# A change to a kernel

A Trainium2 kernel in raw Bass. Each change is traced through the code before it is run; then its result is given, and at the end why.

## The inputs

From the reference program:

~~~python
kernel_name = 'mk_conv_preact_d1_conv_nchw64_r2_aed84a'
~~~

The reference program's inputs, by name, type and shape:

~~~text
x: float32 [8, 32, 64, 64]
L0_conv_deconv_w: float32 [4, 32, 32, 3, 3]
L0_conv_deconv_b: float32 [4, 32]
L0_conv_off_w: float32 [4, 18, 32, 3, 3]
L0_conv_off_b: float32 [4, 18]
L0_conv_dcn_w: float32 [4, 32, 32, 3, 3]
L0_conv_dcn_b: float32 [4, 32]
L0_conv_fin_off_w: float32 [18, 64, 3, 3]
L0_conv_fin_off_b: float32 [18]
L0_conv_fin_dcn_w: float32 [32, 64, 3, 3]
L0_conv_fin_dcn_b: float32 [32]
~~~

## The kernel

This version passes the check below. Parts that the changes do not touch are left out, as marked.

~~~python
import concourse.bass as bass
import numpy as np
from concourse import mybir
from contextlib import ExitStack
ACT = mybir.ActivationFunctionType
ALU = mybir.AluOpType
AX = mybir.AxisListType
F32 = mybir.dt.float32
BF16 = mybir.dt.bfloat16
I32 = mybir.dt.int32
LAYERS = 4
GROUPS = 2
IMG = 4
CH = 32
SIDE = 64
TAPS = 9
PIX = SIDE * SIDE
XP = SIDE + 2
XSIZE = XP * XP
MARGIN = 6
HP = SIDE + 2 * MARGIN
HSIZE = HP * HP
BLK = 4
# ... lines 24 to 32 stand in the diff
    def __init__(self, kind, sources):
        self.kind, self.sources = kind, sources
        self.tiles = 1 if kind == 0 else 2
        self.margin = 3 if kind == 0 else MARGIN
        self.win = BLK + 2 * self.margin
        self.rows = self.win // self.tiles
        self.npos = self.rows * self.win
        self.cols = 32 if kind == 0 else 16
        self.px = BLK * self.cols
        self.chunks = PIX // self.px
        self.blocks = self.cols // BLK
# ... lines 44 to 63 left out
        self.slot = {use: n for n, use in enumerate(order)}
        self.after = {}
        for n in range(len(self.parts)):
            self.after.setdefault(min(2 + n, ngr - 3), []).append(n)
def build(nc, t):
    ctx = ExitStack()
    with ctx:
        def sb(name, shape, dt=F32):
# ... lines 72 to 77 stand in the diff
        A = sb("A", [128, 2, 36 * BIG])
        VT = sb("VT", [128, 16, 128])
        WIN = sb("WIN", [128, 4 * 256])
        AXY = sb("AXY", [128, 2, 3 * 512])
# ... lines 82 to 106 stand in the diff
        weights_loaded = sem("weights_loaded")
        x_loaded = [sem(f"x_loaded{g}") for g in range(GROUPS)]
        gn_step = sem("gn_step")
        gn_done = sem("gn_done")
        gn_root = sem("gn_root")
# ... lines 112 to 118 stand in the diff
        off_free = sem("off_free")
# ... lines 120 to 125 stand in the diff
        win_full = sem("win_full")
        ring_full = sem("ring_full")
        ring_free = sem("ring_free")
        clamp_done = sem("clamp_done")
        hats_full = sem("hats_full")
        smp_full = sem("smp_full")
# ... lines 132 to 138 stand in the diff
        def x_view(group, row, col, rows, cols):
            start = group * XSIZE + row * XP + col
            return X[:, bass.ds(start, rows * XP)].rearrange("p (r c) -> p r c", c=XP)[:, :, 0:cols]
        def h_view(source, row, col, rows, cols):
            start = source * HSIZE + (row + MARGIN) * HP + col + MARGIN
            return H[:, bass.ds(start, rows * HP)].rearrange("p (r c) -> p r c", c=HP)[:, :, 0:cols]
# ... lines 145 to 155 left out
        def wait_alone(eng, semaphore, value):
            eng.wait_ge(semaphore, value)
            eng.sem_inc(passed, 1)
# ... lines 159 to 179 left out
        def sampling(eng, bar_count, final, body, fallback, clears=False):
            barrier(eng, bar_count)
            kind = eng.value_load(FLAG[0:1, 0:1], min_val=0, max_val=2)
            sources = 2 if final else 1
# ... lines 184 to 198 left out
        def turns(sh):
            n = 2
            ngr = len(sh.groups)
            T = dict(window=0, transpose=1, keep=2)
# ... lines 203 to 214 left out
        def turn_base(T, c, p=None):
            per_chunk = WINDOWS * T["n"] + 5
            return c * per_chunk + (2 if p is None else 2 + p * T["n"]) + 1
        block = ctx.enter_context(nc.Block())
        @block.sync
        def _(sp):
            for g in range(GROUPS):
# ... lines 222 to 227 stand in the diff
                sp.wait_ge(gn_done, g + 1)
# ... lines 229 to 265 stand in the diff
                    if first:
                        stage(sh, 0, 0)
                        stage(sh, 1, 1)
                    elif not last:
                        sp.wait_ge(ring_full, (c - 1) * sh.uses + coord_last + 1)
                        stage(sh, c + 1, 1 - par)
                chunk_loop(sp, sh, body, lambda c: None)
            def fallback(sh):
                T = turns(sh)
# ... lines 275 to 282 stand in the diff
                                 gn_store[bass.ds(group, 1)].rearrange("a p (r c) -> p (a r) c", c=SIDE)).then_inc(final_loaded, 16)
                    sp.wait_ge(copied, 1)
# ... lines 285 to 298 stand in the diff
            else:
                wait_alone(eng, weights_loaded, 16 * N_LOADS * (layer + 1))
        @block.tensor
        def _(pe):
# ... lines 303 to 339 stand in the diff
            def sample(sh, source, first, par, tile_of):
                for w in range(4):
                    out = PS[:, w // 2, 144 * (w % 2):144 * (w % 2) + 144]
                    for n in range(sh.tiles):
                        a = A[0:sh.npos, par, n * 36 * sh.px:(n + 1) * 36 * sh.px].rearrange(
                            "p (k y x) -> p k y x", k=36, y=BLK)
                        for img in range(IMG):
                            q = slice(CH * img, CH * (img + 1))
                            mm = nc.tensor.matmul(
# ... lines 349 to 353 left out
            def deform(sh, slot):
                for s in range(sh.sources):
                    for k in range(TAPS):
                        rhs = smp_px(s, 0, sh.blocks).rearrange("p (w k a) -> p w k a", k=TAPS, a=BPIX)[:, :, k, :]
                        mm = nc.tensor.matmul(P[slot][:, 0, 0:sh.px], CW[:, s, 128 * k:128 * (k + 1)], rhs,
                                              start=s == 0 and k == 0, stop=s == sh.sources - 1 and k == TAPS - 1)
                return mm
            def transpose(sh, slot, i, n, column):
                return nc.tensor.transpose(P[slot][0:sh.npos, column // 4, 128 * (column % 4):128 * (column % 4) + 128],
                                           win_view(sh, i)[:, n * sh.npos:(n + 1) * sh.npos], IDENT[:, :])
            def body_of(sh):
                tile_of = lambda s, w, n: (s * sh.blocks + w) * sh.tiles + n
                def use(c, name, j=0):
                    n = sh.slot[name, j]
                    pe.wait_ge(ring_free, c * sh.uses + n + 1)
                    return n % 2
                def part(c, n, par):
                    pe.wait_ge(hats_full, (c + 1) * len(sh.groups))
# ... lines 372 to 378 stand in the diff
                            pe.wait_ge(smp_free, c * len(sh.parts) + 1)
                            slot = use(c, "deform")
                            deform(sh, slot).then_inc(ring_full, 1)
                        elif first and ("deform", 0) == sh.order[sh.slot["coord", j] - 1]:
# ... lines 383 to 389 stand in the diff
                    for j in range(sh.jobs):
                        pe.wait_ge(win_full, c * sh.jobs + j + 1)
                        slot = use(c, "window", j)
                        for i in range(4):
                            ws = i + (4 * (j % 2) if sh.kind == 0 else 0)
                            for n in range(sh.tiles):
                                mm = transpose(sh, slot, ws, n, i * sh.tiles + n)
                        mm.then_inc(ring_full, 1)
                def tail(c):
# ... lines 399 to 402 left out
                    deform(sh, 0).then_inc(ring_full, 1)
                chunk_loop(pe, sh, body, tail)
            def fallback(sh):
                T = turns(sh)
                def chunk(c, par):
                    coord_half[0] = par
                    with pe.Fori(0, WINDOWS) as p:
                        base = turn_base(T, c, p)
                        pe.wait_ge(turn, base + T["transpose"])
                        for s in range(sh.sources):
                            for n in range(sh.tiles):
                                mm = transpose(sh, 0, s, n, s * sh.tiles + n)
# ... lines 415 to 421 stand in the diff
                    pe.wait_ge(turn, turn_base(T, c, WINDOWS))
                    deform_sum(sh).then_inc(turn, 1)
                def deform_sum(sh):
                    for s in range(sh.sources):
                        for k in range(TAPS):
                            rhs = smp_px(s, 4, 4).rearrange("p (w k a) -> p w k a", k=TAPS, a=BPIX)[:, :, k, :]
                            mm = nc.tensor.matmul(P[0][:, 0, 0:sh.px], CW[:, s, 128 * k:128 * (k + 1)], rhs,
                                                  start=s == 0 and k == 0, stop=s == sh.sources - 1 and k == TAPS - 1)
                    return mm
                with pe.Fori(0, sh.chunks // 2) as pair:
                    chunk(2 * pair, 0)
                    chunk(2 * pair + 1, 1)
# ... lines 434 to 440 stand in the diff
                offset_conv(2 if final else 1)
                sampling(pe, bar_count, final, body_of, fallback)
            each_step(pe, layer_start, step)
# ... lines 444 to 450 stand in the diff
            def raster(sh, slot):
                return P[slot][:, 0, 0:sh.px].rearrange("p (w y x) -> p y w x", w=sh.blocks, y=BLK)
            def tmp_view(sh):
                return TMP[:, 0:sh.px].rearrange("p (y w x) -> p y w x", y=BLK, w=sh.blocks)
            def body_of(sh, final):
                ngr = len(sh.groups)
                def out_act(c, slot):
                    act.wait_ge(res_done, c + 1)
                    nc.scalar.activation(tmp_view(sh), raster(sh, slot), ACT.Identity if final else ACT.Relu,
                                         bias=BIAS[:, 1:2]).then_inc(ring_free, 1)
# ... lines 461 to 465 left out
                def body(c, par, first, last):
                    for j in range(ngr):
                        if ("deform", 0) == sh.order[sh.slot["coord", j] - 1]:
                            n = sh.slot["deform", 0]
                            act.wait_ge(ring_full, c * sh.uses + n + 1)
# ... lines 471 to 475 left out
                        act.wait_ge(ring_full, c * sh.uses + n + 1)
# ... lines 477 to 486 left out
                    for j in range(sh.jobs):
                        n = sh.slot["window", j]
                        act.wait_ge(ring_full, c * sh.uses + n + 1)
                        count = 4 * sh.tiles
                        vt = VT[0:sh.npos, j * count:(j + 1) * count, :]
                        src = P[n % 2][0:sh.npos, 0:sh.tiles, :].rearrange("p a (b c) -> p (a b) c", c=128)
                        nc.scalar.activation(vt, src, ACT.Copy).then_inc(ring_free, 1)
                def tail(c):
                    for n in range(len(sh.parts)):
                        read_part(c - 1, n)
                    act.wait_ge(ring_full, c * sh.uses + 1)
                    out_act(c - 1, 0)
                chunk_loop(act, sh, body, tail)
            def fallback_of(sh, final):
                T = turns(sh)
                with act.Fori(0, sh.chunks) as c:
                    with act.Fori(0, WINDOWS) as p:
                        base = turn_base(T, c, p)
                        wait_alone(act, turn, base + T["keep"])
                        count = sh.sources * sh.tiles
                        nc.scalar.activation(VT[:, 0:count, :], P[0][:, 0, 0:128 * count].rearrange(
                            "p (a b) -> p a b", b=128), ACT.Copy).then_inc(turn, 1)
                        for j in range(len(sh.groups)):
                            wait_alone(act, turn, base + T["abs", j])
# ... lines 511 to 519 stand in the diff
                                                 ACT.Copy).then_inc(turn, 1)
                    wait_alone(act, turn, turn_base(T, c, WINDOWS) + 1)
                    nc.scalar.activation(tmp_view(sh), raster(sh, 0), ACT.Identity if final else ACT.Relu,
# ... lines 523 to 531 stand in the diff
            each_step(act, layer_start, step)
# ... lines 533 to 544 stand in the diff
                    last = nc.vector.bn_stats(stats[:, i, :], A[:, g, 512 * i:512 * (i + 1)])
                last.then_inc(gn_step, 1)
                dve.wait_ge(gn_step, done + 1)
                nc.vector.bn_aggr(MX[:, 4 * g:4 * g + 2], stats).then_inc(gn_step, 1)
                dve.wait_ge(gn_step, done + 2)
                nc.vector.tensor_scalar_add(MX[:, 4 * g + 1:4 * g + 2], MX[:, 4 * g + 1:4 * g + 2], EPS).then_inc(gn_step, 1)
                dve.wait_ge(gn_root, g + 1)
                nc.vector.reciprocal(MX[:, 4 * g + 3:4 * g + 4], MX[:, 4 * g + 2:4 * g + 3]).then_inc(gn_step, 1)
                dve.wait_ge(gn_step, done + 4)
# ... lines 554 to 575 stand in the diff
                a = A[0:sh.npos, par, 0:sh.tiles * 36 * sh.px].rearrange("p (n a) -> p n a", n=sh.tiles)
                a = a[:, :, sh.starts[j] * sh.px:sh.starts[j] * sh.px + size]
                hx = buf[:, sh.tiles:sh.tiles + 1, 0:size]
                if sh.tiles > 1:
                    hx = hx.broadcast_to([sh.npos, sh.tiles, size])
                return nc.vector.tensor_tensor(a, buf[:, 0:sh.tiles, 0:size], hx, ALU.mult)
            def body_of(sh, layer, group, final):
                ngr = len(sh.groups)
                def body(c, par, first, last):
                    for j in range(ngr):
                        size = sh.groups[j] * sh.px
                        n = sh.slot["coord", j]
                        if not first and ("deform", 0) == sh.order[n - 1]:
                            dve.wait_ge(ring_free, c * sh.uses + n - 1 + 3)
                            residual(sh, layer, group, c - 1, final).then_inc(res_done, 1)
# ... lines 591 to 593 left out
                        nc.vector.tensor_scalar(buf[:, :, 0:size], buf[:, :, 0:size], 1.0, 1.0, ALU.min,
                                                ALU.subtract).then_inc(clamp_done, 1)
# ... lines 596 to 598 left out
                        product(sh, j, buf, par).then_inc(hats_full, 1)
                def tail(c):
                    dve.wait_ge(ring_free, c * sh.uses + 3)
                    residual(sh, layer, group, c - 1, final).then_inc(res_done, 1)
                chunk_loop(dve, sh, body, tail)
            def fallback_of(sh, layer, group, final):
                T = turns(sh)
                with dve.Fori(0, sh.chunks) as c:
                    dve.wait_ge(turn, turn_base(T, c) - 1)
                    for s in range(sh.sources):
                        mm = nc.vector.memset(smp_px(s, 4, 4), 0.0)
                    mm.then_inc(turn, 1)
                    with dve.Fori(0, WINDOWS) as p:
                        base = turn_base(T, c, p)
                        for j in range(len(sh.groups)):
                            size = sh.groups[j] * sh.px
                            buf = AXY[:, 0, 0:3 * sh.bank].rearrange("p (n a) -> p n a", n=3)
                            dve.wait_ge(turn, base + T["clamp", j])
                            nc.vector.tensor_scalar(buf[:, :, 0:size], buf[:, :, 0:size], 1.0, 1.0, ALU.min,
                                                    ALU.subtract).then_inc(turn, 1)
                            dve.wait_ge(turn, base + T["product", j])
                            product(sh, j, buf, 0).then_inc(turn, 1)
                        for s in range(sh.sources):
                            dve.wait_ge(turn, base + T["add", s])
                            nc.vector.tensor_tensor(smp_px(s, 4, 4), smp_px(s, 4, 4), smp_px(s, 0, 4),
                                                    ALU.add).then_inc(turn, 1)
                    dve.wait_ge(turn, turn_base(T, c, WINDOWS) + 2)
                    residual(sh, layer, group, c, final).then_inc(turn, 1)
# ... lines 627 to 656 stand in the diff
        @block.gpsimd
        def _(pool):
            nc.gpsimd.memset(H[:, :], 0.0)
            def body_of(sh):
                def body(c, par, first, last):
                    row, col = place(sh, c)
                    for j in range(sh.jobs):
                        back = 2 if sh.kind == 0 else 1
                        if j >= back:
                            pool.wait_ge(ring_full, c * sh.uses + sh.slot["window", j - back] + 1)
                        elif not first:
                            pool.wait_ge(ring_full, (c - 1) * sh.uses + sh.slot["window", sh.jobs + j - back] + 1)
# ... lines 669 to 676 left out
            def fallback(sh):
                T = turns(sh)
                with pool.Fori(0, sh.chunks) as c:
                    with pool.Fori(0, WINDOWS) as p:
                        pool.wait_ge(turn, turn_base(T, c, p) + T["window"])
                        for s in range(sh.sources):
                            cp = nc.gpsimd.tensor_copy(win_view(sh, s).rearrange("p (r c) -> p r c", c=sh.win),
# ... lines 684 to 704 stand in the diff
def _tables():
    npos = {0: 100, 1: 128}
    sel = np.zeros((128, 5, TAPS, 128), np.float32)
# ... lines 708 to 771 stand in the diff
        v = np.ascontiguousarray(v)
        feed[f"{name}_dram"] = v
        t[name] = nc.dram_tensor(f"{name}_dram", v.shape, mybir.dt.from_np(v.dtype), kind="ExternalInput").ap()
    t["out"] = nc.dram_tensor("out_dram", a["x"].shape, F32, kind="ExternalOutput").ap()
    build(nc, t)
    return run_bass_kernel_spmd(nc, [feed], core_ids=[0]).results[0]["out_dram"]
~~~

## The check

Each version is built for the chip and then run in the instruction-level simulator with its race detector on. The run must end, and the outputs must be finite and agree with the reference within bounds. A version can fail by a data race, a semaphore race, a deadlock, NaN or inf, wrong values, a read of memory that it has not written, or a refusal by the build. The simulator fills memory that was never written with NaN and refuses most reads of bytes that still belong to an earlier tile. The race detector takes semaphore waits and drains, with what follows from them, as order. Queue order serves between TensorE's matmuls and transposes, except in the row-tile case below; on another engine it does not order a compute instruction's write after an earlier compute instruction's read, whatever the distance. It also counts as data races, when nothing orders them, two engines on one PSUM bank and 32-partition quadrant, reads included; two matmuls from different row tiles of one tiling mode into one bank and quadrant; and two Pool instructions in which different Q7 cores both read or both write the same 16 partitions, the cores being counted from each operand's start partition. A wait on an engine's compute instruction covers its earlier compute instructions. Most reads of SBUF or PSUM bytes last written under another tensor's name are refused, padding included.

## Change 1, to the kernel above

~~~diff
--- before.py
+++ after.py
@@ -24,9 +24,13 @@
 BPIX = BLK * BLK
 BIG = 128
 NBIG = PIX // BIG
-SPLIT_ROWS = 3 * TAPS
-MAIN_ROWS = SPLIT_ROWS + 2
-FULL_ROWS = MAIN_ROWS + 1
+PARTS = 3
+OFFS = 2 * TAPS * IMG
+SPLIT_ROWS = PARTS * TAPS
+ROW_ONE, ROW_PIXEL, ROW_BLOCK = SPLIT_ROWS, SPLIT_ROWS + 1, SPLIT_ROWS + 2
+CONV_ROWS = 8
+CONVS = SIDE // CONV_ROWS
+CONV_PX = CONV_ROWS * SIDE
 EPS = 1e-5
 BOUND0, BOUND1 = 2.0, 5.0
 class Shape:
@@ -72,6 +76,7 @@
             return ctx.enter_context(nc.sbuf_tensor(name, shape, dt))
         def sem(name):
             return ctx.enter_context(nc.semaphore(name))
+        off_store = nc.dram_tensor("off_store", (2, PARTS, TAPS, IMG, PIX), BF16)
         gn_store = nc.dram_tensor("gn_store", (GROUPS, 128, PIX), F32)
         X = sb("X", [128, GROUPS * XSIZE + 8])
         H = sb("H", [128, 2 * HSIZE + 64])
@@ -82,25 +87,21 @@
         SMP0 = sb("SMP0", [128, 8 * 144])
         DW = sb("DW", [128, TAPS * 128])
         TMP = sb("TMP", [128, BIG])
-        OYX = sb("OYX", [128, NBIG * 2 * BIG], BF16)
-        OC = sb("OC", [2 * CH, 2, IMG * BIG], BF16)
-        FOFF = VT[:, 0:4, :].rearrange("p a b -> p (a b)").rearrange("p (n a) -> p n a", n=2)
-        RES1 = VT[:, 4:6, :].rearrange("p a b -> p (a b)")
-        HI = VT[:, 6, :].bitcast(BF16)
-        MID = VT[:, 7, :].bitcast(BF16)
-        OW = sb("OW", [128, 2, 2, TAPS * 128])
+        OC = sb("OC", [128, 2, IMG * BIG], BF16)
+        FOFF = sb("FOFF", [OFFS, 2, CONV_PX])
+        REST = sb("REST", [OFFS, CONV_PX])
+        PART = sb("PART", [OFFS, 2, PARTS, CONV_PX], BF16)
+        OW = sb("OW", [128, 2, TAPS * OFFS])
         CW = sb("CW", [128, 2, TAPS * 128])
         SEL = sb("SEL", [128, 5, TAPS * 128], BF16)
-        BASE = sb("BASE", [128, 2, BIG])
-        BIAS = sb("BIAS", [128, 4])
-        CONST = sb("CONST", [128, 8 + 4 + 2 * 16])
-        MX = sb("MX", [128, NBIG + 8])
+        BIAS = sb("BIAS", [128, 3])
+        CONST = sb("CONST", [128, 9])
+        MX = sb("MX", [128, CONVS + 4])
         FLAG = sb("FLAG", [128, 1], I32)
         IDENT = sb("IDENT", [128, 128])
         SMP = [SMP0, DW]
         P = [ctx.enter_context(nc.psum_tensor(f"P{i}", [128, 3, 512], F32)) for i in range(2)]
         PS = ctx.enter_context(nc.psum_tensor("PS", [128, 2, 512], F32))
-        M1, M2, MDATA = CONST[:, 0:1], CONST[:, 1:2], CONST[:, 2:3]
         bar = sem("bar")
         passed = sem("passed")
         loaded = sem("loaded")
@@ -112,7 +113,6 @@
         gn_stored = sem("gn_stored")
         final_loaded = sem("final_loaded")
         out_stored = sem("out_stored")
-        base_built = sem("base_built")
         conv_full = sem("conv_full")
         conv_free = sem("conv_free")
         off_full = sem("off_full")
@@ -120,6 +120,7 @@
         max_done = sem("max_done")
         split_step = sem("split_step")
         split_done = sem("split_done")
+        parts_stored = [sem(f"parts_stored{i}") for i in range(2)]
         flag_step = sem("flag_step")
         copied = sem("copied")
         oc_full = [sem(f"oc_full{i}") for i in range(2)]
@@ -132,7 +133,8 @@
         smp_free = sem("smp_free")
         res_done = sem("res_done")
         turn = sem("turn")
-        stepwise = [conv_full, conv_free, off_full, off_free, max_done, split_step, split_done, flag_step, copied,
+        stepwise = [conv_full, conv_free, off_full, off_free, max_done, split_step, split_done, *parts_stored, flag_step,
+                    copied,
                     *oc_full, win_full, ring_full, ring_free, clamp_done, hats_full, smp_full, smp_free, res_done, turn]
         credit = [(conv_free, 2), (off_free, 2), (max_done, 2), (split_done, 2), (ring_free, 2), (smp_full, 1),
                   (smp_free, 1), (res_done, 1), (turn, 1)]
@@ -222,6 +224,7 @@
                 src = t["x"][IMG * g:IMG * (g + 1)].rearrange("b c h w -> (b c) (h w)")
                 sp.dma_start(A[:, g, 0:PIX], src).then_inc(x_loaded[g], 16)
             sp.dma_start(SEL[:, :, :].rearrange("p a b -> p (a b)"), t["sel"]).then_inc(loaded, 16)
+            sp.dma_start(OC[:, :, :].rearrange("p a b -> p (a b)"), t["coords"]).then_inc(loaded, 16)
             sp.dma_start(CONST[:, :], t["consts"]).then_inc(loaded, 16)
             sp.dma_start(IDENT[:, :], t["ident"]).then_inc(loaded, 16)
             for g in range(GROUPS):
@@ -229,37 +232,35 @@
                 sp.dma_start(gn_store[g].rearrange("p (r c) -> p r c", c=SIDE),
                              x_view(g, 1, 1, SIDE, SIDE)).then_inc(gn_stored, 16)
             sp.wait_ge(gn_stored, 32)
-            def pick(weights, layer):
-                return weights[bass.ds(layer, 1)].rearrange("a c k o -> (a c) k o")
             def layer_start(layer, final):
-                sp.dma_start(BASE[:, :, :].rearrange("p a b -> p (a b)"), t["basec"]).then_inc(weights_loaded, 16)
-                if not final:
-                    for i in range(IMG):
-                        q = slice(CH * i, CH * (i + 1))
-                        d = DW[q, :].rearrange("p (k o) -> p k o", k=TAPS)[:, :, q]
-                        sp.dma_start(d, pick(t["dc_w"], layer)).then_inc(weights_loaded, 16)
-                        for yx in range(2):
-                            d = OW[q, 0, yx, :].rearrange("p (k o) -> p k o", k=TAPS)[:, :, q]
-                            sp.dma_start(d, pick(t["off_w"][:, yx], layer)).then_inc(weights_loaded, 16)
-                        d = CW[q, 0, :].rearrange("p (k o) -> p k o", k=TAPS)[:, :, q]
-                        sp.dma_start(d, pick(t["dcn_w"], layer)).then_inc(weights_loaded, 16)
-                    sp.dma_start(BIAS[:, :], t["bias"][bass.ds(layer, 1)].rearrange("a p c -> (a p) c")).then_inc(weights_loaded, 16)
+                def load(dst, src):
+                    sp.dma_start(dst, src).then_inc(weights_loaded, 16)
+                def pick(name):
+                    return t[name][bass.ds(layer, 1)].rearrange("a p c -> (a p) c")
+                load(BIAS[:, :], pick("bias"))
+                if final:
+                    for s in range(2):
+                        load(OW[:, s, :], t["fin_off_w"][s])
+                        load(CW[:, s, :], t["fin_dcn_w"][s])
                 else:
-                    for i in range(IMG):
-                        q = slice(CH * i, CH * (i + 1))
-                        for s in range(2):
-                            for yx in range(2):
-                                d = OW[q, s, yx, :].rearrange("p (k o) -> p k o", k=TAPS)[:, :, q]
-                                sp.dma_start(d, t["fin_off_w"][s, yx]).then_inc(weights_loaded, 16)
-                            d = CW[q, s, :].rearrange("p (k o) -> p k o", k=TAPS)[:, :, q]
-                            sp.dma_start(d, t["fin_dcn_w"][s]).then_inc(weights_loaded, 16)
-                    sp.dma_start(BIAS[:, :], t["bias"][LAYERS]).then_inc(weights_loaded, 16)
+                    load(DW[:, :], pick("dc_w"))
+                    load(OW[:, 0, :], pick("off_w"))
+                    load(CW[:, 0, :], pick("dcn_w"))
+            def store_parts():
+                for i in range(CONVS):
+                    sp.wait_ge(split_done, i + 3)
+                    for yx in range(2):
+                        rows = slice(OFFS // 2 * yx, OFFS // 2 * (yx + 1))
+                        dst = off_store[yx].rearrange("s k i x -> (k i) s x")[:, :, CONV_PX * i:CONV_PX * (i + 1)]
+                        sp.dma_start(dst, PART[rows, i % 2, :, :]).then_inc(parts_stored[i % 2], 16)
+                for par in range(2):
+                    sp.wait_ge(parts_stored[par], 16 * 2 * CONVS // 2)
             def stage(sh, c, par):
-                at = (c if sh.kind == 0 else c // 2) * 2 * BIG
-                for img in range(IMG):
-                    for yx in range(2):
-                        sp.dma_start(OC[CH * yx:CH * (yx + 1), par, BIG * img:BIG * (img + 1)],
-                                     OYX[CH * img:CH * (img + 1), bass.ds(at + BIG * yx, BIG)]).then_inc(oc_full[par], 16)
+                at = (c if sh.kind == 0 else c // 2) * BIG
+                for yx in range(2):
+                    src = off_store[yx].rearrange("s k i x -> (s k) i x")[:, :, bass.ds(at, BIG)]
+                    dst = OC[CH * yx:CH * yx + SPLIT_ROWS, par, :].rearrange("p (i x) -> p i x", i=IMG)
+                    sp.dma_start(dst, src).then_inc(oc_full[par], 16)
             def body_of(sh):
                 coord_last = sh.slot["coord", len(sh.groups) - 1]
                 def body(c, par, first, last):
@@ -275,8 +276,15 @@
                 with sp.Fori(0, sh.chunks) as c:
                     sp.wait_ge(turn, turn_base(T, c) - 2)
                     stage(sh, c, 0)
-                    sp.wait_ge(oc_full[0], 16 * 2 * IMG * (c + 1))
+                    for yx in range(2):
+                        row = CH * yx + ROW_BLOCK
+                        sp.dma_start(OC[row:row + 1, 0, :],
+                                     t["blocks"][yx:yx + 1, bass.ds(c // 2 * IMG * BIG, IMG * BIG)]).then_inc(oc_full[0], 16)
+                    sp.wait_ge(oc_full[0], 16 * 4 * (c + 1))
                     sp.sem_inc(turn, 1)
+                wait_alone(sp, turn, turn_base(T, sh.chunks) - 2)
+                sp.dma_start(OC[:, :, :].rearrange("p a b -> p (a b)"), t["coords"]).then_inc(oc_full[0], 16)
+                sp.wait_ge(oc_full[0], 16 * (4 * sh.chunks + 1))
             def step(layer, group, bar_count, final):
                 if final:
                     sp.dma_start(h_view(1, 0, 0, SIDE, SIDE),
@@ -285,14 +293,15 @@
                     sp.dma_start(X[:, bass.ds(group * XSIZE, PIX)],
                                  t["x"][bass.ds(group * IMG, IMG)].rearrange("b c h w -> (b c) (h w)")).then_inc(final_loaded, 16)
                     wait_alone(sp, final_loaded, 32 * group + 32)
+                store_parts()
                 sampling(sp, bar_count, final, body_of, fallback)
                 if final:
                     sp.dma_start(t["out"][bass.ds(group * IMG, IMG)].rearrange("b c h w -> (b c) (h w)"),
                                  X[:, bass.ds(group * XSIZE, PIX)]).then_inc(out_stored, 16)
             each_step(sp, layer_start, step)
             sp.wait_ge(out_stored, 16 * GROUPS)
-        N_LOADS = IMG * 4 + 2
-        N_FINAL_LOADS = IMG * 6 + 2
+        N_LOADS = 4
+        N_FINAL_LOADS = 5
         def wait_weights(eng, layer, final):
             if final:
                 eng.wait_ge(weights_loaded, 16 * (LAYERS * N_LOADS + N_FINAL_LOADS))
@@ -303,37 +312,33 @@
             def layer_start(layer, final):
                 wait_weights(pe, layer, final)
             def first_conv(group):
-                for i in range(SIDE // 8):
+                for i in range(CONVS):
                     pe.wait_ge(conv_free, i + 1)
                     for k in range(TAPS):
                         mm = nc.tensor.matmul(P[0][:, i % 2, :], DW[:, 128 * k:128 * (k + 1)],
-                                              x_view(group, i * 8 + k // 3, k % 3, 8, SIDE),
+                                              x_view(group, i * CONV_ROWS + k // 3, k % 3, CONV_ROWS, SIDE),
                                               start=k == 0, stop=k == TAPS - 1)
                     mm.then_inc(conv_full, 1)
             def offset_conv(sources):
-                with pe.Fori(0, SIDE // BLK) as strip:
-                    for par in range(2):
-                        pe.wait_ge(off_free, 2 * strip + par + 1)
-                        for yx in range(2):
-                            for s in range(sources):
-                                for k in range(TAPS):
-                                    mm = nc.tensor.matmul(
-                                        P[1][:, par, BIG * yx:BIG * (yx + 1)], OW[:, s, yx, 128 * k:128 * (k + 1)],
-                                        h_view(s, strip * BLK + k // 3 - 1, 32 * par + k % 3 - 1, BLK, 32),
-                                        start=s == 0 and k == 0, stop=s == sources - 1 and k == TAPS - 1)
-                        mm.then_inc(off_full, 1)
-            def coord(sh, j, slot, par, rows):
+                for i in range(CONVS):
+                    pe.wait_ge(off_free, i + 1)
+                    for s in range(sources):
+                        for k in range(TAPS):
+                            mm = nc.tensor.matmul(P[1][0:OFFS, i % 2, :], OW[:, s, OFFS * k:OFFS * (k + 1)],
+                                                  h_view(s, i * CONV_ROWS + k // 3 - 1, k % 3 - 1, CONV_ROWS, SIDE),
+                                                  start=s == 0 and k == 0, stop=s == sources - 1 and k == TAPS - 1)
+                    mm.then_inc(off_full, 1)
+            def coord(sh, j, slot, par):
                 for i in range(sh.groups[j]):
                     img, tap = divmod(sh.starts[j] + i, TAPS)
                     for n in range(sh.tiles + 1):
                         yx = 1 if n == sh.tiles else 0
-                        q = CH * yx
                         table = n if sh.kind == 0 else 2 + n
-                        off = OC[q:q + rows, par, BIG * img:BIG * (img + 1)]
+                        off = OC[:, par, BIG * img:BIG * (img + 1)]
                         if sh.kind:
                             off = off.rearrange("p (r h c) -> p h r c", r=BLK, h=2)[:, coord_half[0]]
                         mm = nc.tensor.matmul(P[slot][0:sh.npos, n, i * sh.px:(i + 1) * sh.px],
-                                              SEL[q:q + rows, table, 128 * tap:128 * tap + sh.npos],
+                                              SEL[:, table, 128 * tap:128 * tap + sh.npos],
                                               off, start=True, stop=True)
                 return mm
             coord_half = [0]
@@ -372,7 +377,7 @@
                     pe.wait_ge(smp_free, c * len(sh.parts) + n + 1)
                     sample(sh, *sh.parts[n], par, tile_of).then_inc(smp_full, 1)
                 def body(c, par, first, last):
-                    pe.wait_ge(oc_full[par], 16 * 2 * IMG * (c // 2 + 1))
+                    pe.wait_ge(oc_full[par], 16 * 2 * (c // 2 + 1))
                     coord_half[0] = par
                     for j in range(len(sh.groups)):
                         if not first and ("deform", 0) == sh.order[sh.slot["coord", j] - 1]:
@@ -383,7 +388,7 @@
                             use(c, "deform")
                             pe.drain().then_inc(ring_full, 1)
                         slot = use(c, "coord", j)
-                        coord(sh, j, slot, par, MAIN_ROWS).then_inc(ring_full, 1)
+                        coord(sh, j, slot, par).then_inc(ring_full, 1)
                         if not first:
                             for n in sh.after.get(j, []):
                                 part(c - 1, n, 1 - par)
@@ -415,7 +420,7 @@
                         mm.then_inc(turn, 1)
                         for j in range(len(sh.groups)):
                             pe.wait_ge(turn, base + T["coord", j])
-                            coord(sh, j, 0, 0, FULL_ROWS).then_inc(turn, 1)
+                            coord(sh, j, 0, 0).then_inc(turn, 1)
                         for s in range(sh.sources):
                             pe.wait_ge(turn, base + T["sample", s])
                             sample(sh, s, 0, 0, lambda s, w, n: s * sh.tiles + n).then_inc(turn, 1)
@@ -434,7 +439,7 @@
             def step(layer, group, bar_count, final):
                 if not final:
                     first_conv(group)
-                    pe.wait_ge(conv_free, 8 + 2)
+                    pe.wait_ge(conv_free, CONVS + 2)
                 else:
                     pe.wait_ge(copied, 1)
                     wait_alone(pe, final_loaded, 32 * group + 32)
@@ -444,7 +449,7 @@
         @block.scalar
         def _(act):
             for g in range(GROUPS):
-                act.wait_ge(gn_step, 4 + 4 * g + 3)
+                act.wait_ge(gn_step, 1 + 4 * g + 3)
                 nc.scalar.activation(MX[:, 4 * g + 2:4 * g + 3], MX[:, 4 * g + 1:4 * g + 2], ACT.Sqrt).then_inc(gn_root, 1)
             def layer_start(layer, final):
                 wait_weights(act, layer, final)
@@ -511,9 +516,9 @@
                             size = sh.groups[j] * sh.px
                             buf = AXY[:, 0, 0:3 * sh.bank].rearrange("p (n a) -> p n a", n=3)
                             nc.scalar.activation(buf[:, 0:2, 0:size], P[0][:, 0:2, 0:size], ACT.Abs,
-                                                 bias=CONST[:, bass.ds(8 + p // 4, 1)])
+                                                 bias=CONST[:, bass.ds(LAYERS + 1 + p // 4, 1)])
                             nc.scalar.activation(buf[:, 2, 0:size], P[0][:, 2, 0:size], ACT.Abs,
-                                                 bias=CONST[:, bass.ds(8 + p % 4, 1)]).then_inc(turn, 1)
+                                                 bias=CONST[:, bass.ds(LAYERS + 1 + p % 4, 1)]).then_inc(turn, 1)
                         for s in range(sh.sources):
                             wait_alone(act, turn, base + T["read", s])
                             nc.scalar.activation(smp_px(s, 0, 4).rearrange("p (a b) -> p a b", a=2), PS[:, :, 0:288],
@@ -523,9 +528,9 @@
                                          bias=BIAS[:, 1:2]).then_inc(turn, 1)
             def step(layer, group, bar_count, final):
                 if not final:
-                    for i in range(SIDE // 8):
+                    for i in range(CONVS):
                         act.wait_ge(conv_full, i + 1)
-                        nc.scalar.activation(h_view(0, i * 8, 0, 8, SIDE),
+                        nc.scalar.activation(h_view(0, i * CONV_ROWS, 0, CONV_ROWS, SIDE),
                                              P[0][:, i % 2, :].rearrange("p (r c) -> p r c", c=SIDE), ACT.Relu,
                                              bias=BIAS[:, 0:1]).then_inc(conv_free, 1)
                 sampling(act, bar_count, final, lambda sh: body_of(sh, final), lambda sh: fallback_of(sh, final))
@@ -533,12 +538,9 @@
         @block.vector
         def _(dve):
             nc.vector.memset(X[:, :], 0.0).then_inc(gn_step, 1)
-            nc.vector.memset(DW[:, :], 0.0).then_inc(gn_step, 1)
-            nc.vector.memset(OW[:, :, :, :], 0.0).then_inc(gn_step, 1)
-            nc.vector.memset(CW[:, :, :], 0.0).then_inc(gn_step, 1)
             stats = AXY[:, 0, 0:48].rearrange("p (a b) -> p a b", b=6)
             for g in range(GROUPS):
-                done = 4 + 4 * g
+                done = 1 + 4 * g
                 dve.wait_ge(x_loaded[g], 16)
                 dve.wait_ge(gn_step, done)
                 for i in range(8):
@@ -554,22 +556,18 @@
                 nc.vector.tensor_scalar(x_view(g, 1, 1, SIDE, SIDE), A[:, g, 0:PIX].rearrange("p (r c) -> p r c", c=SIDE),
                                         MX[:, 4 * g:4 * g + 1], MX[:, 4 * g + 3:4 * g + 4], ALU.subtract,
                                         ALU.mult).then_inc(gn_done, 1)
-            dve.wait_ge(loaded, 48)
+            dve.wait_ge(loaded, 64)
             def layer_start(layer, final):
                 wait_weights(dve, layer, final)
-                for yx in range(2):
-                    nc.vector.tensor_scalar(BASE[:, yx, :], BASE[:, yx, :], BIAS[:, 2 + yx:3 + yx], None,
-                                            ALU.add).then_inc(base_built, 1)
-                wait_alone(dve, base_built, 2 * layer + 2)
             def residual(sh, layer, group, c, final):
                 row, col = place(sh, c)
                 tmp = TMP[:, 0:sh.px].rearrange("p (r c) -> p r c", r=BLK)
                 if final:
                     dst = out_view(group, row, col, sh.cols)
-                    flag = CONST[:, 7:8]
+                    flag = CONST[:, LAYERS:LAYERS + 1]
                 else:
                     dst = x_view(group, row + 1, col + 1, BLK, sh.cols)
-                    flag = CONST[:, bass.ds(3 + layer, 1)]
+                    flag = CONST[:, bass.ds(layer, 1)]
                 return nc.vector.scalar_tensor_tensor(dst, dst, flag, tmp, ALU.mult, ALU.add)
             def product(sh, j, buf, par):
                 size = sh.groups[j] * sh.px
@@ -627,30 +625,29 @@
             def step(layer, group, bar_count, final):
                 if final:
                     nc.vector.tensor_copy(h_view(0, 0, 0, SIDE, SIDE), x_view(group, 1, 1, SIDE, SIDE)).then_inc(copied, 1)
-                with dve.Fori(0, SIDE // BLK) as strip:
-                    for par in range(2):
-                        c = 2 * strip + par
-                        dve.wait_ge(off_full, c + 1)
-                        dve.wait_ge(split_done, c + 1)
-                        dve.wait_ge(max_done, c + 1)
-                        for yx in range(2):
-                            where = CONST[:, bass.ds(12 + strip, 1)] if yx == 0 else CONST[:, 28 + par:29 + par]
-                            fo = nc.vector.scalar_tensor_tensor(FOFF[:, par, BIG * yx:BIG * (yx + 1)],
-                                                                P[1][:, par, BIG * yx:BIG * (yx + 1)], where,
-                                                                BASE[:, yx, :], ALU.add, ALU.add)
-                        fo.then_inc(off_free, 1)
-                        dve.wait_ge(off_free, c + 3)
-                        nc.vector.tensor_reduce(MX[:, bass.ds(c, 1)], FOFF[:, par, :], AX.X, ALU.max,
-                                                apply_absolute_value=True).then_inc(max_done, 1)
-                dve.wait_ge(max_done, NBIG + 2)
-                nc.vector.tensor_reduce(MX[:, NBIG:NBIG + 1], MX[:, 0:NBIG], AX.X, ALU.max).then_inc(flag_step, 1)
+                nc.vector.memset(MX[:, :], 0.0).then_inc(flag_step, 1)
                 dve.wait_ge(flag_step, 1)
-                nc.vector.tensor_scalar(MX[:, NBIG + 1:NBIG + 2], MX[:, NBIG:NBIG + 1], MDATA, None, ALU.mult).then_inc(flag_step, 1)
+                for i in range(CONVS):
+                    dve.wait_ge(off_full, i + 1)
+                    dve.wait_ge(split_done, i + 1)
+                    dve.wait_ge(max_done, i + 1)
+                    for strip in range(CONV_ROWS // BLK):
+                        src = P[1][0:OFFS, i % 2, 2 * BIG * strip:2 * BIG * (strip + 1)]
+                        dst = FOFF[:, i % 2, 2 * BIG * strip:2 * BIG * (strip + 1)]
+                        fo = nc.vector.tensor_scalar(dst.rearrange("p (h r c) -> p r h c", h=2, r=BLK),
+                                                     src.rearrange("p (r h c) -> p r h c", h=2, r=BLK),
+                                                     BIAS[0:OFFS, 2:3], None, ALU.add)
+                    fo.then_inc(off_free, 1)
+                    dve.wait_ge(off_free, i + 3)
+                    nc.vector.tensor_reduce(MX[0:OFFS, i:i + 1], FOFF[:, i % 2, :], AX.X, ALU.max,
+                                            apply_absolute_value=True).then_inc(max_done, 1)
+                dve.wait_ge(max_done, CONVS + 2)
+                nc.vector.tensor_reduce(MX[:, CONVS:CONVS + 1], MX[:, 0:CONVS], AX.X, ALU.max).then_inc(flag_step, 1)
                 dve.wait_ge(flag_step, 3)
-                nc.vector.tensor_scalar(MX[:, NBIG + 3:NBIG + 4], MX[:, NBIG + 2:NBIG + 3], BOUND0, None, ALU.is_ge).then_inc(flag_step, 1)
-                nc.vector.tensor_scalar(MX[:, NBIG + 4:NBIG + 5], MX[:, NBIG + 2:NBIG + 3], BOUND1, None, ALU.is_ge).then_inc(flag_step, 1)
+                nc.vector.tensor_scalar(MX[:, CONVS + 2:CONVS + 3], MX[:, CONVS + 1:CONVS + 2], BOUND0, None, ALU.is_ge).then_inc(flag_step, 1)
+                nc.vector.tensor_scalar(MX[:, CONVS + 3:CONVS + 4], MX[:, CONVS + 1:CONVS + 2], BOUND1, None, ALU.is_ge).then_inc(flag_step, 1)
                 dve.wait_ge(flag_step, 5)
-                nc.vector.tensor_tensor(FLAG[:, :], MX[:, NBIG + 3:NBIG + 4], MX[:, NBIG + 4:NBIG + 5], ALU.add).then_inc(flag_step, 1)
+                nc.vector.tensor_tensor(FLAG[:, :], MX[:, CONVS + 2:CONVS + 3], MX[:, CONVS + 3:CONVS + 4], ALU.add).then_inc(flag_step, 1)
                 sampling(dve, bar_count, final, lambda sh: body_of(sh, layer, group, final),
                          lambda sh: fallback_of(sh, layer, group, final))
             each_step(dve, layer_start, step)
@@ -684,21 +681,21 @@
                                                        h_view(s, (p // 4) * 16, (p % 4) * 16, sh.win, sh.win))
                         cp.then_inc(turn, 1)
             def step(layer, group, bar_count, final):
-                with pool.Fori(0, SIDE // BLK) as strip:
-                    for par in range(2):
-                        c = 2 * strip + par
-                        wait_alone(pool, off_free, c + 3)
-                        nc.gpsimd.tensor_scalar(HI[:, :], FOFF[:, par, :], M1, None, ALU.mult).then_inc(split_step, 1)
-                        pool.wait_ge(split_step, 3 * c + 1)
-                        nc.gpsimd.tensor_tensor(RES1[:, :], FOFF[:, par, :], HI[:, :], ALU.subtract).then_inc(split_step, 1)
-                        wait_alone(pool, split_step, 3 * c + 2)
-                        nc.gpsimd.tensor_scalar(MID[:, :], RES1[:, :], M2, None, ALU.mult).then_inc(split_step, 1)
-                        pool.wait_ge(split_step, 3 * c + 3)
-                        nc.gpsimd.tensor_tensor(OYX[:, bass.ds(c * 2 * BIG, 2 * BIG)], RES1[:, :], MID[:, :],
-                                                ALU.subtract).then_inc(split_done, 1)
-                        pool.wait_ge(split_done, c + 3)
+                for i in range(CONVS):
+                    foff, part = FOFF[:, i % 2, :], PART[:, i % 2]
+                    pool.wait_ge(off_free, i + 3)
+                    if i >= 2:
+                        pool.wait_ge(parts_stored[i % 2], 16 * 2 * (i // 2))
+                    nc.gpsimd.tensor_copy(part[:, 0, :], foff).then_inc(split_step, 1)
+                    pool.wait_ge(split_step, 3 * i + 1)
+                    nc.gpsimd.tensor_tensor(REST[:, :], foff, part[:, 0, :], ALU.subtract).then_inc(split_step, 1)
+                    pool.wait_ge(split_step, 3 * i + 2)
+                    nc.gpsimd.tensor_copy(part[:, 1, :], REST[:, :]).then_inc(split_step, 1)
+                    pool.wait_ge(split_step, 3 * i + 3)
+                    nc.gpsimd.tensor_tensor(part[:, 2, :], REST[:, :], part[:, 1, :], ALU.subtract).then_inc(split_done, 1)
+                    pool.wait_ge(split_done, i + 3)
                 pool.wait_ge(flag_step, 2)
-                nc.gpsimd.partition_all_reduce(MX[:, NBIG + 2:NBIG + 3], MX[:, NBIG + 1:NBIG + 2], 128,
+                nc.gpsimd.partition_all_reduce(MX[:, CONVS + 1:CONVS + 2], MX[:, CONVS:CONVS + 1], 128,
                                                bass.bass_isa.ReduceOp.max).then_inc(flag_step, 1)
                 sampling(pool, bar_count, final, body_of, fallback, clears=True)
             each_step(pool, lambda layer, final: None, step, clears=True)
@@ -708,64 +705,66 @@
     tables = [(0, 0, 0), (0, 1, 0), (1, 0, 0), (1, 0, 1), (1, 1, 0)]
     for n, (kind, yx, tile) in enumerate(tables):
         win, rows, margin = (10, 10, 3) if kind == 0 else (16, 8, 6)
-        for q in range(0, 128, 32):
-            for k in range(TAPS):
-                for s in range(3):
-                    sel[q + s * TAPS + k, n, k, :] = 1.0
-                pos = np.arange(npos[kind])
-                at = pos % win if yx else pos // win + rows * tile
-                shift = (k % 3 if yx else k // 3) - 1
-                sel[q + SPLIT_ROWS, n, k, :npos[kind]] = shift + margin - at
-                sel[q + SPLIT_ROWS + 1, n, k, :] = 1.0
-                sel[q + SPLIT_ROWS + 2, n, k, :] = 1.0
-    base = np.zeros((128, 2, BLK, 32), np.float32)
-    consts = np.zeros((128, 44), np.float32)
-    for q in range(0, 128, 32):
-        consts[q + TAPS:q + SPLIT_ROWS, 0] = 1.0
-        consts[q + 2 * TAPS:q + SPLIT_ROWS, 1] = 1.0
-        consts[q:q + SPLIT_ROWS, 2] = 1.0
-        base[q + SPLIT_ROWS] = 1.0
-        base[q + SPLIT_ROWS + 1, 0] = np.arange(BLK)[:, None]
-        base[q + SPLIT_ROWS + 1, 1] = np.arange(32)[None, :] % BLK
-        base[q + SPLIT_ROWS + 2, 1] = np.arange(32)[None, :] // BLK * BLK
-        consts[q + SPLIT_ROWS + 2, 12:28] = np.arange(16) * BLK
-        consts[q + SPLIT_ROWS + 2, 28:30] = [0.0, 32.0]
-    consts[:, 3:8] = [0.0, 1.0, 1.0, 0.0, 1.0]
-    consts[:, 8:12] = -6.0 - 16.0 * np.arange(4)
-    return sel, base.reshape(128, 2 * BIG), consts, np.eye(128, dtype=np.float32)
+        q = CH * yx
+        for k in range(TAPS):
+            for s in range(PARTS):
+                sel[q + s * TAPS + k, n, k, :] = 1.0
+            pos = np.arange(npos[kind])
+            at = pos % win if yx else pos // win + rows * tile
+            shift = (k % 3 if yx else k // 3) - 1
+            sel[q + ROW_ONE, n, k, :npos[kind]] = shift + margin - at
+            sel[q + ROW_PIXEL, n, k, :] = 1.0
+            sel[q + ROW_BLOCK, n, k, :] = 1.0
+    pixels = np.arange(BIG)
+    coords = np.zeros((128, 2, IMG, BIG), np.float32)
+    for yx in range(2):
+        coords[CH * yx + ROW_ONE] = 1.0
+        coords[CH * yx + ROW_PIXEL] = pixels % BLK if yx else pixels // 32
+    blocks = np.zeros((2, NBIG, IMG, BIG), np.float32)
+    for c in range(NBIG):
+        blocks[0, c] = c // 2 * BLK
+        blocks[1, c] = c % 2 * 32 + pixels % 32 // BLK * BLK
+    consts = np.zeros((128, 9), np.float32)
+    consts[:, 0:5] = [0.0, 1.0, 1.0, 0.0, 1.0]
+    consts[:, 5:9] = -6.0 - 16.0 * np.arange(4)
+    return dict(sel=sel.reshape(128, -1), coords=coords.reshape(128, -1), blocks=blocks.reshape(2, -1)), consts
 def kernel(**inputs):
     import concourse.bacc as bacc
     import ml_dtypes
     from concourse.bass_utils import run_bass_kernel_spmd
     a = {k.replace("L0_conv_", ""): np.asarray(v) for k, v in inputs.items()}
     L = LAYERS
-    def off_layout(w):
-        lead = w.shape[:-4]
-        w = w.reshape(*lead, TAPS, 2, w.shape[-3], TAPS)
-        w = np.moveaxis(w, [-4, -3, -2, -1], [-1, -4, -3, -2])
-        return np.concatenate([w, w, w, np.zeros(w.shape[:-1] + (5,), w.dtype)], axis=-1)
-    def off_bias(b):
-        b = b.reshape(TAPS, 2).T
-        b = np.concatenate([b, b, b, np.zeros((2, 5), b.dtype)], axis=-1)
-        return np.concatenate([b] * 4, axis=-1)
-    dc = a["deconv_w"][:, :, :, ::-1, ::-1].reshape(L, CH, CH, TAPS).transpose(0, 1, 3, 2)
-    dcn = a["dcn_w"].reshape(L, CH, CH, TAPS).transpose(0, 2, 3, 1)
-    fin_off = off_layout(a["fin_off_w"])
-    fin_off = fin_off.reshape(2, 2, CH, TAPS, 32).transpose(1, 0, 2, 3, 4)
-    fin_dcn = a["fin_dcn_w"].reshape(CH, 2, CH, TAPS).transpose(1, 2, 3, 0)
-    bias = np.zeros((L + 1, 128, 4), np.float32)
+    def diagonal(w):
+        full = np.zeros((IMG, CH, TAPS, IMG, CH), w.dtype)
+        for i in range(IMG):
+            full[i, :, :, i] = w
+        return full.reshape(128, TAPS * 128)
+    def diagonal_off(w):
+        w = w.reshape(TAPS, 2, CH, TAPS)
+        full = np.zeros((IMG, CH, TAPS, 2, TAPS, IMG), w.dtype)
+        for i in range(IMG):
+            full[i, :, :, :, :, i] = w.transpose(2, 3, 1, 0)
+        return full.reshape(128, TAPS * OFFS)
+    dc = np.stack([diagonal(w[:, :, ::-1, ::-1].reshape(CH, CH, TAPS).transpose(0, 2, 1)) for w in a["deconv_w"]])
+    dcn = np.stack([diagonal(w.reshape(CH, CH, TAPS).transpose(1, 2, 0)) for w in a["dcn_w"]])
+    off = np.stack([diagonal_off(w.reshape(2 * TAPS, CH, TAPS)) for w in a["off_w"]])
+    fin_off, fin_dcn = a["fin_off_w"], a["fin_dcn_w"]
+    fin_off = np.stack([diagonal_off(fin_off[:, CH * s:CH * (s + 1)].reshape(2 * TAPS, CH, TAPS)) for s in range(2)])
+    fin_dcn = np.stack([diagonal(fin_dcn[:, CH * s:CH * (s + 1)].reshape(CH, CH, TAPS).transpose(1, 2, 0))
+                        for s in range(2)])
+    bias = np.zeros((L + 1, 128, 3), np.float32)
     for l in range(L + 1):
         dcn_b = a["dcn_b"][l] if l < L else a["fin_dcn_b"]
         off_b = a["off_b"][l] if l < L else a["fin_off_b"]
         if l < L:
-            bias[l, :, 0] = np.concatenate([a["deconv_b"][l]] * IMG)
-        bias[l, :, 1] = np.concatenate([dcn_b] * IMG)
-        bias[l, :, 2:4] = off_bias(off_b).T
-    sel, base, consts, ident = _tables()
-    arrays = {
-        "x": a["x"], "dc_w": dc, "off_w": off_layout(a["off_w"]), "dcn_w": dcn, "fin_off_w": fin_off, "fin_dcn_w": fin_dcn,
-        "bias": bias, "sel": sel.reshape(128, -1).astype(ml_dtypes.bfloat16), "basec": base, "consts": consts, "ident": ident,
-    }
+            bias[l, :, 0] = np.tile(a["deconv_b"][l], IMG)
+        bias[l, :, 1] = np.tile(dcn_b, IMG)
+        bias[l, :OFFS, 2] = np.repeat(off_b.reshape(TAPS, 2).T.reshape(-1), IMG)
+    tables, consts = _tables()
+    arrays = {"x": a["x"], "dc_w": dc, "off_w": off, "dcn_w": dcn, "fin_off_w": fin_off, "fin_dcn_w": fin_dcn, "bias": bias,
+              "consts": consts, "ident": np.eye(128, dtype=np.float32)}
+    for name, table in tables.items():
+        arrays[name] = table.astype(ml_dtypes.bfloat16)
     nc = bacc.Bacc("TRN2", target_bir_lowering=False, num_devices=1)
     feed, t = {}, {}
     for name, v in arrays.items():
~~~

### Trace

1. The diff in order.
- Constants: adds PARTS, OFFS=72, CONVS=8, CONV_PX=512 and the row names; drops MAIN_ROWS and FULL_ROWS.
- Buffers: adds DRAM `off_store` and SBUF FOFF, REST, PART; OC has 128 rows; OW, BIAS, CONST, MX shrink; OYX, BASE and the VT aliases go.
- Semaphores: `base_built` goes, two `parts_stored` come.
- SP: loads OC from `coords`, loads whole weight matrices, adds `store_parts`, stages from DRAM; the fallback adds block rows and a final reload.
- PE: offset convolution into `P[1][0:72, i%2]`, coord over 128 rows.
- ACT: counts and CONST columns.
- DVE: three memsets and BASE go; new evacuation, maximum and MX memset.
- Pool: new split through `tensor_copy`.
- Host: tables and weight layouts.

2. Space. SBUF per partition: X 34880, H 46464, A 36864, VT 8192, WIN 4096, AXY 12288, SMP0 and DW 9216, TMP 512 give 152512 bytes. OC 2048, FOFF 4096, REST 2048, PART 6144, OW 5184, CW 9216, SEL 11520 and small ones 612 add 40868. The total, 193380, is under about 208 KiB by far more than padding.

3. Start-up counts. Four DMAs now increment `loaded`, and DVE waits 64. The X memset gives `gn_step` 1, then four per group; `done = 1 + 4*g` and ACT's `1 + 4*g + 3` give 4 and 8, the values after the EPS add. DW, OW and CW lose their zeroing, but each load now covers whole rows of the matrix, zeros included. Loads are 4 per layer and 5 in the final, equal to N_LOADS and N_FINAL_LOADS.

4. Is the bias row of the final layer right, now that `pick("bias")` uses `layer`? The caller is left out. The removed `wait_alone(base_built, 2 * layer + 2)` ran in the final too, where the total is 10, so a layer of 4 fits it; row 4 is the final bias.

5. Does `nc.vector.memset(MX...)` overwrite normalisation scalars still being read? DVE queue order would not order that. `gn_done` is incremented by the reader; SP runs `sp.wait_ge(gn_done, g + 1)` for both groups before it issues any weight load, and DVE waits `weights_loaded` before step. Hence the chain orders the write. For later steps, the last MX read produces FLAG, which the engines load after `barrier`; the barrier's lines are left out, but FLAG's read needs that instruction's completion.

6. Flag counts: memset 1, column reduce 2, Pool all-reduce 3, two comparisons 5, FLAG 6. Pool waits 2 and DVE waits 1, 3, 5. MX has 12 columns; 0-7 maxima, 8-11 the rest. Rows 72-127 are zero from the memset, harmless to a maximum of absolute values.

7. Offset convolution. With credit 2, trips 0 and 1 pass `off_free` 1 and 2; trip 2 waits 3, after evacuation 0; trip 7 waits 8, after evacuation 5. Banks alternate, so DVE reads one while PE writes the other. M=72 with N=512 fills one fp32 bank, `start` at the first matmul. As the Trainium skill's PSUM page states, the clear covers that bank and the written quadrants; no other group is open there. `conv_free` reaches 10 after eight, matching `CONVS + 2`.

8. FOFF reuse. For trip i DVE waits `split_done` and `max_done` at i+1; at i=2 that is 3, after Pool's last subtract and the reduce of trip 0. Both evacuations precede the `off_free` increment, which Pool awaits at i+3. All FOFF rows used are 0 to 71.

9. The split. Each Pool instruction waits its predecessor: `split_step` 3i+1, 3i+2, 3i+3 and `split_done` i+3. REST is rewritten only after the previous last subtract. All operands start at partition 0, so Q7 cores line up. All are SBUF, as the GpSimd rule requires.

10. Can PART be rewritten while a store reads it? Trip i's two DMAs add 32 to `parts_stored[i%2]`. Trip 2 waits 32, trip 7 waits 96. Trip 2's DMAs are issued only after `split_done` 5, behind that wait, so no later DMA can fill the count early. The Trainium skill's DMA page warns of precisely that sharing; here each parity has one pair in flight. The end wait is `16*2*8//2` = 128 on both.

11. `off_store` before its read: eight trips cover 4096 pixels, three parts and both yx. SP waits for all stores before `stage`. Its rewrite in the next step follows `split_done`, which chains through DVE to PE, which awaited every `oc_full` in the windowed chunks; in the fallback SP awaits `oc_full[0]` itself.

12. Layout. Weight columns are yx, tap, image; rows 36*yx+4*tap+img match `(k i)`, and the bias repeat matches. DVE writes `(h r c)` per four-row strip, so big block 4i+2*strip+h starts at 128 times that, which `at` reads. OC then has rows `(s k)`, as SEL expects.

13. Coord over 128 rows: are unused rows finite? `coords` writes all of OC, zeros outside the named rows; stage overwrites 0-26 and 32-58. SEL's y tables are zero in the x rows and conversely. Windowed chunks need ROW_BLOCK zero, and it is. PE waits 32 per stage, two DMAs; stage of c+1 follows the coord of c-1 as printed.

14. Fallback. Four DMAs per chunk: 64(c+1) is awaited before `turn`. Block values, c//2*4 and c%2*32 plus the column block, agree with the old tables. Could the reload hit a PE read or leave ROW_BLOCK dirty? It waits `turn` at chunks*per_chunk+1, all turns done, then awaits 16*(4*64+1), so zeros return before the next step. Only parity 0 was touched.

15. CONST: columns 0-4 are the residual flags, 5-8 the window biases; indices `layer`, `LAYERS` and `LAYERS + 1 + p // 4` agree. Host transposes for dc, dcn and the final halves equal the former ones.

16. No fault survived. The riskiest new access is the MX memset behind the normalisation reads, closed by `sp.wait_ge(gn_done, g + 1)` ahead of the weight loads; next is the PART reuse, closed by `parts_stored`. The forecast is a pass, with the left-out barrier and step lines as the remaining doubt.

Verdict before the run: it passes the check (chance of passing: 83 in 100).

### Result

The version passed the check.

## Why change 1 passed

A near version read memory that it had not written, or went out of bounds:

~~~text
RuntimeError: Attempt to read data for sbuf tensor PART (id: 18) accessed memory that's uninitialized
~~~

From that version to this one:

~~~diff
--- before.py
+++ after.py
@@ -249,5 +249,5 @@
             def store_parts():
                 for i in range(CONVS):
-                    sp.wait_ge(split_done, i + 1)
+                    sp.wait_ge(split_done, i + 3)
                     for yx in range(2):
                         rows = slice(OFFS // 2 * yx, OFFS // 2 * (yx + 1))
~~~

The place most easily broken is the first read of PART by SP's stores. `credit` holds `(split_done, 2)`, so `split_done` starts each step at 2, not 0. Pool raises it once per trip, on the subtract that writes `part[:, 2, :]`, after the other two parts are written and awaited through `split_step`. So trip i is complete at i + 3. `sp.wait_ge(split_done, i + 3)` asks for 3 on trip 0 and 10 on trip 7, each one increment past the trip before.

The near version differs only in that wait: `sp.wait_ge(split_done, i + 1)`. Trips 0 and 1 ask for 1 and 2, which the credit alone meets, so the stores can read both PART halves before Pool has written anything. Later trips would run two ahead as well. The message names PART as uninitialized; it does not name the instruction, but Pool reads each part only after waiting for its own write, and the one differing line guards the stores, so a store is the reader.

The rule comes from the code: a consumer's wait for data on a credited semaphore must add the credit, while DVE's wait here for a free FOFF half, `dve.wait_ge(split_done, i + 1)`, uses the credit and does not add it. That a read of unwritten bytes is refused comes from the check and the message.

In the other direction, `pool.wait_ge(parts_stored[i % 2], 16 * 2 * (i // 2))` keeps Pool from overwriting a half still being stored.

On a chip. No chip run of this version is shown, and a pass in the simulator leaves that open.

The trace in hindsight. The forecast was right. Steps 9 and 10 carry it: step 9 gives `split_done` the value i+3 after trip i, and step 10 has trip 2's stores wait for 5, which recounts as credit 2 plus three increments. Step 10 asked only about rewriting PART; it did not set trip 0's wait of 3 against the credit of 2 for the first read, the place where the near version failed. Step 16 ranked the MX memset first and PART reuse second, and left out that first read. Steps 4 and 5 rested partly on left-out lines, the loop over layers and the barrier; the pass settles both for the simulator only.

To carry over. When a change adds a consumer that waits on a semaphore with initial credit, add the credit to the count and check that the first trip's wait cannot be met before the producer's first increment.
